# A change to a kernel

A Trainium2 kernel in raw Bass. Each change is traced through the code before it is run; then its result is given, and at the end why.

## The inputs

From the reference program:

~~~python
kernel_name = 'mk_vit_tower_postln_d1_tok_img1024_r4_a997c1'
~~~

The reference program's inputs, by name, type and shape:

~~~text
x: float32 [64, 3, 64, 64]
L0_tok_W: float32 [256, 768]
L0_tok_b: float32 [256]
L0_attn_Wq: float32 [256, 256]
L0_attn_Wk: float32 [256, 256]
L0_attn_Wv: float32 [256, 256]
L0_attn_Wo: float32 [256, 256]
L0_attn_lambda_q1: float32 [8]
L0_attn_lambda_k1: float32 [8]
L0_attn_lambda_q2: float32 [8]
L0_attn_lambda_k2: float32 [8]
L0_attn_subln_g: float32 [16]
L0_ffn_w_gate: int32 [768, 256]
L0_ffn_w_up: int32 [768, 256]
L0_ffn_w_down: int32 [256, 768]
~~~

## The kernel

This version passes the check below.

~~~python
from contextlib import ExitStack
import concourse.bass as bass
from concourse import mybir
import math
P = 128
F32 = mybir.dt.float32
F32R = mybir.dt.float32r
I32 = mybir.dt.int32
ALU = mybir.AluOpType
ACT = mybir.ActivationFunctionType
AX_X = mybir.AxisListType.X
DEPTH = 12
LAMBDA_INIT = 0.8 - 0.6 * math.exp(-0.3 * DEPTH)
EPS = 1e-5
WEIGHT_SCALE = 1.0 / 127.0
RSQRT_SEED = float(0x5F3759DF)
def vit_layer(nc, x, tok_w, wqkv, wo, w_gate, w_up, w_down, small, out):
    n_pairs, _, k_tok, pair_tokens = x.shape
    k_model, dim = wqkv.shape[1], wo.shape[2]
    k_hidden = w_down.shape[1] // dim
    hd = dim // 32
    vd = 2 * hd
    groups = 2 * n_pairs
    pairs8 = P // vd
    seq = P // pairs8
    images = P // seq
    tokens = groups * P
    chunk = 2 * P
    chunks = tokens // chunk
    tiles = chunk // P
    heads = dim // vd
    score_scale = float(hd) ** -0.5
    assert pairs8 == 8 and seq == 16 and k_model == 2 and dim == 256 and k_tok == k_hidden
    with ExitStack() as ctx:
        def sb(name, shape, dt=F32):
            return ctx.enter_context(nc.sbuf_tensor(name, shape, dt))
        def sem(name):
            return ctx.enter_context(nc.semaphore(name))
        small_sb = sb("small_sb", [P, small.shape[1]])
        part, at = {}, 0
        for name, width in small_parts(hd):
            part[name] = small_sb[:, at:at + width]
            at += width
        cos_sb, sin_sb, qmask, imask = part["cos"], part["sin"], part["query_mask"], part["image_mask"]
        ident, gain, tok_b = part["identity"], part["gain"], part["tok_b"]
        lam_in = part["lambdas"].rearrange("p (a d) -> p a d", a=4)
        gain_sb = sb("gain_sb", [P, 1])
        lam_prod = sb("lam_prod", [P, 2, hd])
        lam_sum = sb("lam_sum", [P, 2])
        lam_exp = sb("lam_exp", [P, 2])
        neg_lam = sb("neg_lam", [P, 1])
        ident_r = sb("ident_r", [P, P], F32R)
        ones = sb("ones", [P, 1])
        raw = [sb(f"raw{n}", [P, 1536]) for n in range(3)]
        tok_w_f = raw[0][:, :].rearrange("p (k m) -> p k m", k=k_tok)
        wqkv_f = raw[1][:, :].rearrange("p (k m) -> p k m", k=k_model)
        ffn_f = [raw[2][:, :], raw[0][:, :], raw[1][:, :]]
        ffn_i = [a.bitcast(I32) for a in ffn_f]
        wo_f = sb("wo_f", [P, k_model, dim])
        tok_w_hi, tok_w_lo = (sb(f"tok_w_{h}", [P, k_tok, dim], F32R) for h in ("hi", "lo"))
        wqkv_hi, wqkv_lo = (sb(f"wqkv_{h}", [P, k_model, 3 * dim], F32R) for h in ("hi", "lo"))
        wo_hi, wo_lo = (sb(f"wo_{h}", [P, k_model, dim], F32R) for h in ("hi", "lo"))
        ffn_hi, ffn_lo = ([sb(f"gate_{h}", [P, 1536], F32R), sb(f"up_{h}", [P, 1536], F32R), old[:].rearrange("p k m -> p (k m)")]
                          for h, old in (("hi", tok_w_hi), ("lo", tok_w_lo)))
        lo_abs = sb("lo_abs", [P, 768], mybir.dt.bfloat16)
        lo_sums = sb("lo_sums", [P, 6])
        lo_sum = sb("lo_sum", [P, 1])
        lo_flag = sb("lo_flag", [1, 1])
        x_f = sb("x_f", [P, 3, k_tok, pair_tokens])
        split_hi, split_lo = (sb(f"split_{h}", [P, 2 * k_tok * pair_tokens], F32R) for h in ("hi", "lo"))
        x_hi, x_lo = (a[:, :].rearrange("p (s k t) -> p s k t", s=2, k=k_tok) for a in (split_hi, split_lo))
        hid_hi, hid_lo = (a[:, :].rearrange("p (s j t) -> p s j t", s=2, j=k_hidden) for a in (split_hi, split_lo))
        hT_hi, hT_lo = (sb(f"hT_{h}", [P, k_model, tokens], F32R) for h in ("hi", "lo"))
        h1T_hi, h1T_lo = (sb(f"h1T_{h}", [P, k_model, tokens], F32R) for h in ("hi", "lo"))
        v_all = sb("v_all", [P, groups, dim])
        h1_all = sb("h1_all", [P, groups, dim])
        hT_f = sb("hT_f", [P, k_model, pair_tokens])
        qk_cos = sb("qk_cos", [P, 2 * dim])
        qk_sin = sb("qk_sin", [P, 2 * dim])
        qk_rot = sb("qk_rot", [P, 2 * dim])
        qx = sb("qx", [P, 2, images, pairs8, seq])
        kx = sb("kx", [P, 2, images, 2, seq])
        sc = sb("sc", [P, images, 2, 2, seq])
        w_diff = sb("w_diff", [P, 2, images, seq])
        row_max = sb("row_max", [P, images * 4])
        row_sum = sb("row_sum", [P, images * 4])
        row_inv = sb("row_inv", [P, images, 2, 2])
        wT = sb("wT", [P, 2 * P])
        wx = sb("wx", [P, 2, pairs8, images, seq])
        o_sq = sb("o_sq", [P, dim])
        var = sb("var", [P, heads + 1])
        rs_y = sb("rs_y", [P, heads + 1])
        rs_t = sb("rs_t", [P, heads + 1])
        o_norm = sb("o_norm", [P, dim])
        onT_f = sb("onT_f", [P, k_model, P])
        onT_hi, onT_lo = (sb(f"onT_{h}", [P, k_model, P], F32R) for h in ("hi", "lo"))
        h1T_f = sb("h1T_f", [P, k_model, P])
        stats = sb("stats", [P, 6])
        mv = sb("mv", [P, 2])
        scratch = x_f[:, :, :, :].rearrange("p n k t -> p (n k t)")
        silu_sb = scratch[:, 0:2 * chunk].rearrange("p (s t) -> p s t", s=2)
        hid_f = scratch[:, 2 * chunk:4 * chunk].rearrange("p (s t) -> p s t", s=2)
        z_res = scratch[:, 4 * chunk:8 * chunk].rearrange("p (s i t) -> p s i t", s=2, i=tiles)
        z_out = scratch[:, 8 * chunk:12 * chunk].rearrange("p (i t) -> p i t", i=4)
        z_stats = sb("z_stats", [P, tiles, 6])
        z_mv = sb("z_mv", [P, tiles, 2])
        z_var, z_root, z_tmp = sb("z_var", [P, tiles]), sb("z_root", [P, tiles]), sb("z_tmp", [P, tiles])
        bank = [ctx.enter_context(nc.psum_tensor(f"bank{n}", [P, 512], F32)) for n in range(8)]
        tok_ps = bank[0][:, :].rearrange("p (m t) -> p m t", m=k_model)
        qk_ps = bank[1][:, :]
        v_ps, h1T_ps = bank[2][:, 0:dim], bank[2][:, dim:2 * dim]
        qT_ps, kT_ps = bank[3][:, 0:dim], bank[3][:, dim:2 * dim]
        s_ps = bank[4][:, :]
        wT_ps = bank[5][:, 0:dim]
        o_ps = bank[7][:, 0:dim]
        beside_values = groups - 3
        onT_ps = [bank[7 if g < beside_values else 5][:, dim:2 * dim] for g in range(groups)]
        y_ps = [bank[{1: 0, 3: 1, 4: 3, 6: 3}.get(g, 6)][:, 0:dim] for g in range(groups)]
        def hidden_ps(n):
            return bank[n % 2 if n < taken else (0, 1, 3, 5)[(n - taken) % 4]]
        z_ps = [[bank[4][:, 0:dim], bank[4][:, dim:2 * dim] if c < chunks - 1 else bank[7][:, 0:dim]] for c in range(chunks)]
        halves, part_k = range(2), [slice(h * k_tok // 2, (h + 1) * k_tok // 2) for h in range(2)]
        x0_in, tok_w_in = ([sem(f"{what}_in{h}") for h in halves] for what in ("x0", "tok_w"))
        x_in = [sem(f"x_in{n}") for n in range(n_pairs)]
        small_in, wqkv_in, wo_in = sem("small_in"), sem("wqkv_in"), sem("wo_in")
        ffn_in = [sem(f"ffn_in{n}") for n in range(3)]
        gain_ready, lam_summed, lam_exped, kx_zeroed, ident_ready = (
            sem("gain_ready"), sem("lam_summed"), sem("lam_exped"), sem("kx_zeroed"), sem("ident_ready"))
        first_hi_ready, first_lo_ready = sem("first_hi_ready"), sem("first_lo_ready")
        wqkv_hi_ready, wqkv_lo_ready, wo_lo_ready = sem("wqkv_hi_ready"), sem("wqkv_lo_ready"), sem("wo_lo_ready")
        wo_scaled, wo_hi_ready = sem("wo_scaled"), sem("wo_hi_ready")
        ffn_hi_ready, ffn_lo_ready, lo_summed, lo_totalled, lo_flag_done, lo_flag_ready = (
            sem("ffn_hi_ready"), sem("ffn_lo_ready"), sem("lo_summed"), sem("lo_totalled"),
            sem("lo_flag_done"), sem("lo_flag_ready"))
        x_hi_ready, x_lo_ready = sem("x_hi_ready"), sem("x_lo_ready")
        tok_done, hT_f_ready, hT_hi_ready, hT_lo_ready = (
            sem("tok_done"), sem("hT_f_ready"), sem("hT_hi_ready"), sem("hT_lo_ready"))
        qkv_done, rope_done, v_saved, qkT_done, kx_ready, qx_ready = (
            sem("qkv_done"), sem("rope_done"), sem("v_saved"), sem("qkT_done"), sem("kx_ready"), sem("qx_ready"))
        s_done, s_shifted, e_ready, w_ready, wT_done, wT_saved, wx_ready, o_done = (
            sem("s_done"), sem("s_shifted"), sem("e_ready"), sem("w_ready"), sem("wT_done"),
            sem("wT_saved"), sem("wx_ready"), sem("o_done"))
        sq_ready, on_ready, onT_done, onT_f_ready, onT_hi_ready, onT_lo_ready, y_done, h1_ready = (
            sem("sq_ready"), sem("on_ready"), sem("onT_done"), sem("onT_f_ready"), sem("onT_hi_ready"),
            sem("onT_lo_ready"), sem("y_done"), sem("h1_ready"))
        h1T_done, h1T_f_ready, h1T_hi_ready, h1T_lo_ready = (
            sem("h1T_done"), sem("h1T_f_ready"), sem("h1T_hi_ready"), sem("h1T_lo_ready"))
        gate_up_done, silu_done, hid_f_ready, hid_hi_ready, hid_lo_ready, down_done, z_read, z_ready = (
            sem("gate_up_done"), sem("silu_done"), sem("hid_f_ready"), sem("hid_hi_ready"),
            sem("hid_lo_ready"), sem("down_done"), sem("z_read"), sem("z_ready"))
        stored = [sem(f"stored{n}") for n in range(4)]
        dve_own = sem("dve_own")
        act_own = sem("act_own")
        first_step, last_step = -3, groups + 3
        fork = groups - 2
        before = {8: (4, 5), 9: (8, 9), 10: (12, 13), 11: (16, 17)}
        after = {7: (0, 1, 2, 3), 8: (6, 7), 9: (10, 11), 10: (14, 15)}
        taken = 18
        down_at = {9: 0, 10: 1}
        assert groups == 8 and tiles == 2 and taken == (chunks - 1) * k_hidden
        def at_least(eng, semaphore, value):
            if value > 0:
                eng.wait_ge(semaphore, value)
        def exists(t):
            return 0 <= t < groups
        def cols(t):
            return slice(t * P, (t + 1) * P)
        def half_of(n):
            return n // 2, slice(n % 2 * 768, (n % 2 + 1) * 768)
        block = ctx.enter_context(nc.Block())
        @block.sync
        def _(sp):
            for h in halves:
                sp.dma_start(x_f[:, 0, part_k[h], :], x[0, :, part_k[h], :]).then_inc(x0_in[h], 16)
            sp.dma_start(small_sb[:, :], small).then_inc(small_in, 16)
            sp.dma_start(wqkv_f, wqkv).then_inc(wqkv_in, 16)
            sp.dma_start(x_f[:, 1, :, :], x[1]).then_inc(x_in[1], 16)
            sp.dma_start(wo_f[:, :, :], wo).then_inc(wo_in, 16)
            for n in range(2, n_pairs):
                if n == 3:
                    sp.wait_ge(first_lo_ready, 4)
                sp.dma_start(x_f[:, n % 3, :, :], x[n]).then_inc(x_in[n], 16)
            for n, w in enumerate((w_gate, w_up, w_down)):
                if n == 1:
                    sp.wait_ge(first_hi_ready, 4)
                    sp.wait_ge(first_lo_ready, 4)
                if n == 2:
                    sp.wait_ge(wqkv_hi_ready, 1)
                    sp.wait_ge(wqkv_lo_ready, 1)
                sp.dma_start(ffn_i[n], w).then_inc(ffn_in[n], 16)
            for n in range(groups):
                sp.wait_ge(z_ready, n + 1)
                sp.dma_start(out[n * P:(n + 1) * P, :], z_out[:, n % 4, :]).then_inc(stored[n % 4], 16)
            for n in range(4):
                sp.wait_ge(stored[n], 16 * (groups // 4))
        @block.gpsimd
        def _(pool):
            nc.gpsimd.memset(kx[:], 0.0).then_inc(kx_zeroed, 1)
            def minus(dst, a, b):
                return nc.gpsimd.tensor_tensor(dst, a, b, ALU.subtract)
            def patches_lo(p):
                pool.wait_ge(x_hi_ready, p)
                at_least(pool, tok_done, p - 1)
                minus(x_lo[:, p % 2], x_f[:, p % 3], x_hi[:, p % 2].bitcast(F32)).then_inc(x_lo_ready, 1)
            def norm_lo(g):
                pool.wait_ge(h1T_hi_ready, g + 1)
                minus(h1T_lo[:, :, cols(g)], h1T_f[:], h1T_hi[:, :, cols(g)].bitcast(F32)).then_inc(h1T_lo_ready, 1)
            patches_lo(1)
            for t in range(first_step, last_step + 1):
                if t == -1:
                    pool.wait_ge(wo_hi_ready, 1)
                    minus(wo_lo[:], wo_f[:], wo_hi[:].bitcast(F32)).then_inc(wo_lo_ready, 1)
                if exists(t - 3):
                    pool.wait_ge(onT_hi_ready, t - 2)
                    at_least(pool, y_done, t - 3)
                    minus(onT_lo[:], onT_f[:], onT_hi[:].bitcast(F32)).then_inc(onT_lo_ready, 1)
                if exists(t - 5) and t < groups:
                    norm_lo(t - 5)
                p = (t + 3) // 2
                if t % 2 == 1 and 1 <= p < n_pairs:
                    pool.wait_ge(hT_hi_ready, p + 1)
                    where = slice(p * 2 * P, (p + 1) * 2 * P)
                    minus(hT_lo[:, :, where], hT_f[:], hT_hi[:, :, where].bitcast(F32)).then_inc(hT_lo_ready, 1)
                p = (t + 5) // 2
                if t % 2 == 1 and 2 <= p < n_pairs:
                    patches_lo(p)
                n = t + 1
                if 0 <= n < 6:
                    w, piece = half_of(n)
                    pool.wait_ge(ffn_hi_ready, n + 1)
                    minus(ffn_lo[w][:, piece], ffn_f[w][:, piece], ffn_hi[w][:, piece].bitcast(F32)).then_inc(ffn_lo_ready, 1)
                if t >= groups - 1:
                    norm_lo(t - 4)
        @block.scalar
        def _(act):
            for h in halves:
                act.dma_start(tok_w_f[:, part_k[h], :], tok_w[:, part_k[h], :]).then_inc(tok_w_in[h], 16)
            flat = "p a b -> p (a b)"
            def copy(dst, src, **kw):
                return nc.scalar.activation(dst, src, ACT.Copy, **kw)
            for h in halves:
                act.wait_ge(x0_in[h], 16)
                copy(x_hi[:, 0, part_k[h]], x_f[:, 0, part_k[h]]).then_inc(first_hi_ready, 1)
                act.wait_ge(tok_w_in[h], 16)
                copy(tok_w_hi[:, part_k[h]], tok_w_f[:, part_k[h]]).then_inc(first_hi_ready, 1)
            act.wait_ge(small_in, 16)
            copy(ident_r[:], ident).then_inc(ident_ready, 1)
            act.wait_ge(wqkv_in, 16)
            copy(wqkv_hi[:], wqkv_f).then_inc(wqkv_hi_ready, 1)
            def patches_hi(p):
                act.wait_ge(x_in[p], 16)
                at_least(act, tok_done, p - 1)
                copy(x_hi[:, p % 2], x_f[:, p % 3]).then_inc(x_hi_ready, 1)
            patches_hi(1)
            def after_wo():
                act.wait_ge(wo_in, 16)
                act.wait_ge(gain_ready, 1)
                copy(wo_f[:], wo_f[:], scale=gain_sb[:, 0:1]).then_inc(wo_scaled, 1)
                act.wait_ge(wo_scaled, 1)
                copy(wo_hi[:], wo_f[:]).then_inc(wo_hi_ready, 1)
                act.wait_ge(lam_summed, 1)
                nc.scalar.activation(lam_exp[:, :], lam_sum[:, :], ACT.Exp).then_inc(lam_exped, 1)
            def silu(n):
                act.wait_ge(gate_up_done, n + 1)
                at_least(act, hid_f_ready, n - 1)
                nc.scalar.activation(silu_sb[:, n % 2, :], hidden_ps(n)[:, 0:chunk], ACT.Silu,
                                     scale=WEIGHT_SCALE).then_inc(silu_done, 1)
            def hidden_hi(n):
                c, j = n // k_hidden, n % k_hidden
                act.wait_ge(hid_f_ready, n + 1)
                at_least(act, down_done, (c - 1) * tiles)
                copy(hid_hi[:, c % 2, j, :], hid_f[:, n % 2, :]).then_inc(hid_hi_ready, 1)
            def squares(g):
                act.wait_ge(o_done, g + 1)
                at_least(act, on_ready, g)
                nc.scalar.activation(o_sq[:, :], o_ps, ACT.Square).then_inc(sq_ready, 1)
            def norm_hi(g):
                act.wait_ge(h1T_done, g + 1)
                at_least(act, h1T_lo_ready, g)
                h1T = h1T_ps.rearrange("p (k t) -> p k t", k=k_model)
                copy(h1T_f[:], h1T).then_inc(h1T_f_ready, 1)
                copy(h1T_hi[:, :, cols(g)], h1T).then_inc(h1T_hi_ready, 1)
            def normed_output_hi(g):
                if exists(g):
                    act.wait_ge(onT_done, g + 1)
                    at_least(act, onT_lo_ready, g)
                    at_least(act, y_done, g)
                    copy(onT_f[:].rearrange(flat), onT_ps[g]).then_inc(onT_f_ready, 1)
                    copy(onT_hi[:].rearrange(flat), onT_ps[g]).then_inc(onT_hi_ready, 1)
            for t in range(first_step, last_step + 1):
                if t < groups:
                    normed_output_hi(t - 3)
                if exists(t - 1):
                    act.wait_ge(wT_done, t)
                    at_least(act, wx_ready, t - 1)
                    copy(wT[:, :], wT_ps).then_inc(wT_saved, 1)
                if exists(t):
                    act.wait_ge(s_shifted, t + 1)
                    nc.scalar.activation(sc[:], sc[:], ACT.Exp, scale=score_scale).then_inc(e_ready, 1)
                if exists(t - 2):
                    squares(t - 2)
                if exists(t + 1):
                    act.wait_ge(qkT_done, t + 2)
                    at_least(act, s_done, t + 1)
                    if t == -1:
                        act.wait_ge(kx_zeroed, 1)
                    kT = kT_ps.rearrange("p (g m s) -> p g m s", g=2, m=images)
                    copy(kx[0:64, :, :, 0, :], kT[0:64])
                    copy(kx[64:128, :, :, 1, :], kT[64:128]).then_inc(kx_ready, 1)
                if t >= groups:
                    normed_output_hi(t - 3)
                if exists(t - 5) and groups - 2 <= t < groups:
                    norm_hi(t - 5)
                if exists(t + 1):
                    qT = qT_ps.rearrange("p (n s) -> p n s", s=seq)
                    for i in range(pairs8):
                        last = copy(qx[:, :, :, i, :].rearrange("p g m s -> p (g m) s"), qT, scale=qmask[:, i:i + 1])
                    last.then_inc(qx_ready, 1)
                p = (t + 3) // 2
                if t % 2 == 1 and p < n_pairs:
                    act.wait_ge(tok_done, p + 1)
                    if p == 0:
                        act.wait_ge(small_in, 16)
                    at_least(act, hT_lo_ready, p)
                    for k in range(k_model):
                        last = nc.scalar.activation(hT_f[:, k, :], tok_ps[:, k, :], ACT.Identity, bias=tok_b[:, k:k + 1])
                    last.then_inc(hT_f_ready, 1)
                    act.wait_ge(hT_f_ready, p + 1)
                    copy(hT_hi[:, :, p * 2 * P:(p + 1) * 2 * P], hT_f[:]).then_inc(hT_hi_ready, 1)
                if exists(t + 2):
                    act.wait_ge(qkv_done, t + 3)
                    copy(v_all[:, t + 2, :], v_ps).then_inc(v_saved, 1)
                if t == -2:
                    after_wo()
                for n in before.get(t, ()):
                    silu(n)
                for n in before.get(t, ()):
                    hidden_hi(n)
                for n in after.get(t, ()):
                    silu(n)
                    if n % 2 == 1 and n != after[t][-1]:
                        hidden_hi(n - 1)
                        hidden_hi(n)
                if exists(t - 5) and exists(t + 2):
                    norm_hi(t - 5)
                if t >= groups - 1:
                    norm_hi(t - 4)
                p = (t + 5) // 2
                if t % 2 == 1 and 2 <= p < n_pairs:
                    patches_hi(p)
                n = t + 1
                if 0 <= n < 6:
                    w, piece = half_of(n)
                    act.wait_ge(ffn_in[w], 16)
                    if w == 2:
                        act.wait_ge(tok_done, n_pairs)
                    copy(ffn_hi[w][:, piece], ffn_i[w][:, piece])
                    copy(ffn_f[w][:, piece], ffn_i[w][:, piece]).then_inc(ffn_hi_ready, 1)
                n = t
                if 0 <= n < 6:
                    w, piece = half_of(n)
                    act.wait_ge(ffn_lo_ready, n + 1)
                    at_least(act, lo_summed, n)
                    nc.scalar.activation(lo_abs[:, :], ffn_lo[w][:, piece].bitcast(F32), ACT.Abs,
                                         accum_out=lo_sums[:, n:n + 1]).then_inc(lo_summed, 1)
                for n in after.get(t, ())[-2:]:
                    hidden_hi(n)
            for n in range(taken, chunks * k_hidden):
                silu(n)
                if n > taken:
                    hidden_hi(n - 1)
            hidden_hi(chunks * k_hidden - 1)
        @block.vector
        def _(dve):
            marks = [0]
            def mark(ins):
                marks[0] += 1
                ins.then_inc(dve_own, 1)
                return marks[0]
            def need(n):
                dve.wait_ge(dve_own, n)
            def rsqrt(y, v, tmp):
                n = mark(nc.vector.tensor_scalar(y.bitcast(I32), v.bitcast(I32), 1, None, ALU.logical_shift_right))
                yield
                need(n)
                n = mark(nc.vector.tensor_scalar(y.bitcast(I32), y.bitcast(I32), -1.0, RSQRT_SEED, ALU.mult, ALU.add))
                for _ in range(3):
                    yield
                    need(n)
                    n = mark(nc.vector.scalar_tensor_tensor(tmp, y, -0.5, y, ALU.mult, ALU.mult))
                    yield
                    need(n)
                    n = mark(nc.vector.tensor_tensor(tmp, tmp, v, ALU.mult))
                    yield
                    need(n)
                    n = mark(nc.vector.scalar_tensor_tensor(y, tmp, 1.5, y, ALU.add, ALU.mult))
                need(n)
            def hidden(n):
                dve.wait_ge(silu_done, n + 1)
                at_least(dve, hid_hi_ready, n - 1)
                at_least(dve, hid_lo_ready, n - 1)
                nc.vector.tensor_tensor(hid_f[:, n % 2, :], silu_sb[:, n % 2, :], hidden_ps(n)[:, chunk:2 * chunk],
                                        ALU.mult).then_inc(hid_f_ready, 1)
            def hidden_lo(n):
                c, j = n // k_hidden, n % k_hidden
                dve.wait_ge(hid_hi_ready, n + 1)
                nc.vector.tensor_tensor(hid_lo[:, c % 2, j, :], hid_f[:, n % 2, :], hid_hi[:, c % 2, j, :].bitcast(F32),
                                        ALU.subtract).then_inc(hid_lo_ready, 1)
            def outputs(c):
                made = []
                for i in range(tiles):
                    g = c * tiles + i
                    dve.wait_ge(down_done, g + 1 if c == chunks - 1 else (c + 1) * tiles)
                    at_least(dve, z_ready, (c - 1) * tiles)
                    nc.vector.scalar_tensor_tensor(z_res[:, c % 2, i, :], z_ps[c][i], WEIGHT_SCALE * WEIGHT_SCALE,
                                                   h1_all[:, g, :], ALU.mult, ALU.add).then_inc(z_read, 1)
                    yield
                for i in range(tiles):
                    dve.wait_ge(z_read, c * tiles + i + 1)
                    made.append(mark(nc.vector.bn_stats(z_stats[:, i, :], z_res[:, c % 2, i, :])))
                yield
                for i in range(tiles):
                    need(made[i])
                    last = mark(nc.vector.bn_aggr(z_mv[:, i, :], z_stats[:, i, :]))
                yield
                need(last)
                last = mark(nc.vector.tensor_scalar(z_var[:, :], z_mv[:, :, 1], EPS, None, ALU.add))
                yield
                need(last)
                yield from rsqrt(z_root[:, :], z_var[:, :], z_tmp[:, :])
                for i in range(tiles):
                    g = c * tiles + i
                    at_least(dve, stored[g % 4], 16 * (g // 4))
                    nc.vector.tensor_scalar(z_out[:, g % 4, :], z_res[:, c % 2, i, :], z_mv[:, i, 0:1], z_root[:, i:i + 1],
                                            ALU.subtract, ALU.mult).then_inc(z_ready, 1)
                    yield
            def take(tiles_taken, *shadows):
                for first in range(0, len(tiles_taken), 2):
                    for operation in (hidden, hidden_lo):
                        for n in tiles_taken[first:first + 2]:
                            operation(n)
                            for other in shadows:
                                next(other, None)
                                next(other, None)
            for h in halves:
                dve.wait_ge(first_hi_ready, 2 * h + 1)
                nc.vector.tensor_tensor(x_lo[:, 0, part_k[h]], x_f[:, 0, part_k[h]], x_hi[:, 0, part_k[h]].bitcast(F32),
                                        ALU.subtract).then_inc(first_lo_ready, 1)
                dve.wait_ge(first_hi_ready, 2 * h + 2)
                nc.vector.tensor_tensor(tok_w_lo[:, part_k[h]], tok_w_f[:, part_k[h]], tok_w_hi[:, part_k[h]].bitcast(F32),
                                        ALU.subtract).then_inc(first_lo_ready, 1)
            dve.wait_ge(small_in, 16)
            nc.vector.tensor_scalar(gain_sb[:, :], gain, 1.0 - LAMBDA_INIT, None, ALU.mult).then_inc(gain_ready, 1)
            need(mark(nc.vector.tensor_tensor(lam_prod[:, :, :], lam_in[:, 0::2, :], lam_in[:, 1::2, :], ALU.mult)))
            nc.vector.tensor_reduce(lam_sum[:, :], lam_prod[:, :, :], AX_X, ALU.add).then_inc(lam_summed, 1)
            nc.vector.memset(ones[:, :], 1.0)
            dve.wait_ge(wqkv_hi_ready, 1)
            nc.vector.tensor_tensor(wqkv_lo[:], wqkv_f, wqkv_hi[:].bitcast(F32), ALU.subtract).then_inc(wqkv_lo_ready, 1)
            dve.wait_ge(hT_hi_ready, 1)
            nc.vector.tensor_tensor(hT_lo[:, :, 0:2 * P], hT_f[:], hT_hi[:, :, 0:2 * P].bitcast(F32),
                                    ALU.subtract).then_inc(hT_lo_ready, 1)
            ending = iter(())
            for t in range(first_step, last_step + 1):
                if t == 0:
                    dve.wait_ge(lam_exped, 1)
                    need(mark(nc.vector.tensor_tensor(neg_lam[:, :], lam_exp[:, 1:2], lam_exp[:, 0:1], ALU.subtract)))
                    need(mark(nc.vector.tensor_scalar(neg_lam[:, :], neg_lam[:, :], LAMBDA_INIT, None, ALU.subtract)))
                sc3 = sc[:].rearrange("p m g r s -> p (m g r) s")
                rms, norm = exists(t - 2), exists(t - 4)
                if t == fork:
                    dve.wait_ge(lo_summed, 6)
                    nc.vector.tensor_reduce(lo_sum[:, :], lo_sums[:, :], AX_X, ALU.add).then_inc(lo_totalled, 1)
                if exists(t):
                    dve.wait_ge(s_done, t + 1)
                    s3 = s_ps.rearrange("p (r s) -> p r s", s=seq)
                    max_made = mark(nc.vector.tensor_reduce(row_max[:, :], s3, AX_X, ALU.max))
                if norm:
                    dve.wait_ge(y_done, t - 3)
                    stats_made = mark(nc.vector.bn_stats(stats[:, :], y_ps[t - 4]))
                if exists(t):
                    need(max_made)
                    nc.vector.tensor_tensor(sc3, s3, row_max[:, :].unsqueeze(2).broadcast_to([P, images * 4, seq]),
                                            ALU.subtract).then_inc(s_shifted, 1)
                if t == fork:
                    dve.wait_ge(lo_flag_done, 1)
                    nc.vector.tensor_copy(lo_flag[:, :], hidden_ps(0)[0:1, 0:1]).then_inc(lo_flag_ready, 1)
                if exists(t):
                    dve.wait_ge(e_ready, t + 1)
                    made = mark(nc.vector.tensor_reduce(row_sum[:, :], sc3, AX_X, ALU.add))
                    need(made)
                    made = mark(nc.vector.reciprocal(row_inv[:].rearrange("p m g r -> p (m g r)"), row_sum[:, :]))
                    need(made)
                    made = mark(nc.vector.tensor_scalar(row_inv[:, :, :, 1], row_inv[:, :, :, 1], neg_lam[:, 0:1], None, ALU.mult))
                    need(made)
                    weights_made = mark(nc.vector.tensor_tensor(
                        sc3, sc3, row_inv[:].rearrange("p m g r -> p (m g r)").unsqueeze(2)
                        .broadcast_to([P, images * 4, seq]), ALU.mult))
                if exists(t):
                    need(weights_made)
                    at_least(dve, wT_done, t)
                    nc.vector.tensor_tensor(w_diff[:].rearrange("p g m s -> p m g s"), sc[:, :, :, 0, :], sc[:, :, :, 1, :],
                                            ALU.add).then_inc(w_ready, 1)
                used = slice(0 if rms else heads, heads + 1 if norm else heads)
                if rms:
                    dve.wait_ge(sq_ready, t - 1)
                    squares_made = mark(nc.vector.tensor_reduce(var[:, 0:heads], o_sq[:, :].rearrange("p (h d) -> p h d", d=vd),
                                                                AX_X, ALU.add))
                if norm:
                    need(stats_made)
                    norm_made = mark(nc.vector.bn_aggr(mv[:, :], stats[:, :]))
                if rms:
                    need(squares_made)
                    last = mark(nc.vector.tensor_scalar(var[:, 0:heads], var[:, 0:heads], 1.0 / vd, EPS, ALU.mult, ALU.add))
                if norm:
                    need(norm_made)
                    last = mark(nc.vector.tensor_scalar(var[:, heads:], mv[:, 1:2], EPS, None, ALU.add))
                root = iter(())
                if rms or norm:
                    need(last)
                    root = rsqrt(rs_y[:, used], var[:, used], rs_t[:, used])
                    next(root)
                if exists(t - 1):
                    dve.wait_ge(wT_saved, t)
                    at_least(dve, o_done, t - 1)
                    for m in range(images):
                        last = nc.vector.tensor_scalar(
                            wx[:, :, :, m, :].rearrange("p g i s -> p (g i) s"), wT[:, :].rearrange("p (n s) -> p n s", s=seq),
                            imask[:, m:m + 1], None, ALU.mult)
                        if m == images - 1:
                            last.then_inc(wx_ready, 1)
                        next(root, None)
                if t == last_step:
                    take(after[t - 1], root)
                elif t >= groups:
                    take(before[t], root, ending)
                for _ in root:
                    pass
                if rms:
                    at_least(dve, onT_done, t - 2)
                    nc.vector.tensor_tensor(o_norm[:, :].rearrange("p (h d) -> p h d", d=vd),
                                            o_ps.rearrange("p (h d) -> p h d", d=vd),
                                            rs_y[:, 0:heads].unsqueeze(2).broadcast_to([P, heads, vd]),
                                            ALU.mult).then_inc(on_ready, 1)
                if norm:
                    nc.vector.tensor_scalar(h1_all[:, t - 4, :], y_ps[t - 4], mv[:, 0:1], rs_y[:, heads:heads + 1],
                                            ALU.subtract, ALU.mult).then_inc(h1_ready, 1)
                if exists(t + 2):
                    dve.wait_ge(qkv_done, t + 3)
                    half = hd // 2
                    n = 2 * dim // hd
                    src = qk_ps.rearrange("p (n e j) -> p n e j", n=n, e=2)
                    sin_out = qk_sin[:, :].rearrange("p (n e j) -> p n e j", n=n, e=2)
                    sin_b = sin_sb.unsqueeze(1).broadcast_to([P, n, half])
                    nc.vector.scalar_tensor_tensor(sin_out[:, :, 0, :], src[:, :, 1, :], -1.0, sin_b, ALU.mult, ALU.mult)
                    next(root, None)
                    nc.vector.tensor_tensor(sin_out[:, :, 1, :], src[:, :, 0, :], sin_b, ALU.mult)
                    next(root, None)
                    made = mark(nc.vector.tensor_tensor(
                        qk_cos[:, :].rearrange("p (n d) -> p n d", n=n), qk_ps.rearrange("p (n d) -> p n d", n=n),
                        cos_sb.unsqueeze(1).broadcast_to([P, n, hd]), ALU.mult))
                    next(root, None)
                    need(made)
                    at_least(dve, qkT_done, t + 2)
                    nc.vector.tensor_tensor(qk_rot[:, :], qk_cos[:, :], qk_sin[:, :], ALU.add).then_inc(rope_done, 1)
                if t in down_at:
                    for _ in ending:
                        pass
                    ending = outputs(down_at[t])
                if t < groups:
                    take(before.get(t, ()))
                if t == last_step:
                    take(before[t], ending)
                elif t < last_step - 1:
                    take(after.get(t, ()), ending)
            for c in range(chunks - 2, chunks):
                if c == chunks - 1:
                    rest = range(taken, chunks * k_hidden)
                    for n in rest:
                        hidden(n)
                        next(ending, None)
                        if n > taken:
                            hidden_lo(n - 1)
                            next(ending, None)
                    hidden_lo(rest[-1])
                for _ in ending:
                    pass
                ending = outputs(c)
                next(ending)
                next(ending)
            for _ in ending:
                pass
        @block.tensor
        def _(pe):
            col_tiles = 4
            def tile_rows(c):
                return slice(c * P // col_tiles, (c + 1) * P // col_tiles)
            def tile_blocks(c):
                return slice(c * images // col_tiles, (c + 1) * images // col_tiles)
            def matmul(dst, a, b, first, last):
                return nc.tensor.matmul(dst, a, b, start=first, stop=last)
            def tokenise(p, feature_tiles):
                n = p % 2
                for m in feature_tiles:
                    for term, (w, patches) in enumerate(((tok_w_hi, x_hi), (tok_w_hi, x_lo), (tok_w_lo, x_hi))):
                        for k in range(k_tok):
                            if p == 0 and m == 0 and k % (k_tok // 2) == 0:
                                h = k // (k_tok // 2)
                                pe.wait_ge(first_lo_ready if term else first_hi_ready, 2 * h + (1 if term == 1 else 2))
                            last = matmul(tok_ps[:, m, :], w[:, k, m * P:(m + 1) * P], patches[:, n, k, :],
                                          term == 0 and k == 0, term == 2 and k == k_tok - 1)
                if feature_tiles[-1] == k_model - 1:
                    last.then_inc(tok_done, 1)
            def hidden(n, with_lo):
                c, j = n // k_hidden, n % k_hidden
                toks = slice(c * chunk, (c + 1) * chunk)
                if n == 1:
                    pe.wait_ge(h1_ready, 4)
                if j == 0:
                    pe.wait_ge(h1T_lo_ready, (c + 1) * tiles)
                if n == taken + 2:
                    pe.wait_ge(h1_ready, groups)
                    pe.wait_ge(onT_hi_ready, groups)
                else:
                    at_least(pe, hid_f_ready, n - 1 if n < taken + 2 else n - 3)
                for which in range(2):
                    dst = hidden_ps(n)[:, which * chunk:(which + 1) * chunk]
                    for k in range(k_model):
                        at = slice(k * k_hidden * P + j * P, k * k_hidden * P + (j + 1) * P)
                        w_hi, w_lo = ffn_hi[which][:, at], ffn_lo[which][:, at]
                        matmul(dst, w_hi, h1T_hi[:, k, toks], k == 0, False)
                        last = matmul(dst, w_hi, h1T_lo[:, k, toks], False, k == k_model - 1 and not with_lo)
                        if with_lo:
                            last = matmul(dst, w_lo, h1T_hi[:, k, toks], False, k == k_model - 1)
                last.then_inc(gate_up_done, 1)
            def down(c, with_lo):
                if c == 0:
                    pe.wait_ge(s_shifted, groups)
                if c == chunks - 1:
                    pe.wait_ge(on_ready, groups)
                at_least(pe, z_read, c * tiles)
                order = [(i, j) for i in range(tiles) for j in range(k_hidden)]
                if c == chunks - 1:
                    order = sorted(order, key=lambda step: step[1])
                for i, j in order:
                    pe.wait_ge(hid_lo_ready, c * k_hidden + j + 1)
                    w_hi, w_lo = (w[2][:, j * dim:(j + 1) * dim] for w in (ffn_hi, ffn_lo))
                    h_hi, h_lo = hid_hi[:, c % 2, j, cols(i)], hid_lo[:, c % 2, j, cols(i)]
                    matmul(z_ps[c][i], h_hi, w_hi, j == 0, False)
                    if with_lo:
                        matmul(z_ps[c][i], h_hi, w_lo, False, False)
                    last = matmul(z_ps[c][i], h_lo, w_hi, False, j == k_hidden - 1)
                    if j == k_hidden - 1:
                        last.then_inc(down_done, 1)
            def weighted_values(group):
                pe.wait_ge(wx_ready, group + 1)
                pe.wait_ge(v_saved, group + 1)
                at_least(pe, on_ready, group)
                at_least(pe, onT_hi_ready, min(group, beside_values))
                for g in range(2):
                    for i in range(pairs8):
                        col = (g * pairs8 + i) * vd
                        for c in range(col_tiles):
                            last = matmul(o_ps[tile_rows(c), col:col + vd],
                                          wx[:, g, i, tile_blocks(c), :].rearrange("p m s -> p (m s)"),
                                          v_all[:, group, col:col + vd], True, True)
                last.then_inc(o_done, 1)
            def norm_transposes(g):
                pe.wait_ge(h1_ready, g + 1)
                pe.wait_ge(v_saved, min(g + 8, groups))
                at_least(pe, h1T_hi_ready, g)
                for k in range(k_model):
                    last = nc.tensor.transpose(h1T_ps[:, k * P:(k + 1) * P], h1_all[:, g, k * P:(k + 1) * P], ident)
                last.then_inc(h1T_done, 1)
            def output_transposes(t):
                if exists(t - 3):
                    pe.wait_ge(on_ready, t - 2)
                    if t >= groups:
                        pe.wait_ge(wT_saved, groups)
                    at_least(pe, onT_hi_ready, t - 3)
                    for g in range(k_model):
                        last = nc.tensor.transpose(onT_ps[t - 3][:, g * P:(g + 1) * P], o_norm[:, g * P:(g + 1) * P], ident)
                    last.then_inc(onT_done, 1)
            def scores(t):
                if exists(t - 2) and not exists(t):
                    weighted_values(t - 2)
                if exists(t):
                    pe.wait_ge(qx_ready, t + 1)
                    pe.wait_ge(kx_ready, t + 1)
                    at_least(pe, s_shifted, t)
                    for m in range(images):
                        for g in range(2):
                            col = (m * 2 + g) * 2 * seq
                            for c in range(col_tiles):
                                last = matmul(s_ps[tile_rows(c), col:col + 2 * seq],
                                              qx[:, g, m, tile_blocks(c), :].rearrange("p i s -> p (i s)"),
                                              kx[:, g, m, :, :].rearrange("p r s -> p (r s)"), True, True)
                    last.then_inc(s_done, 1)
                if t < groups:
                    output_transposes(t)
                if exists(t - 1):
                    pe.wait_ge(w_ready, t)
                    at_least(pe, wT_saved, t - 1)
                    for g in range(2):
                        last = nc.tensor.transpose(wT_ps[:, g * P:(g + 1) * P],
                                                   w_diff[:, g, :, :].rearrange("p m s -> p (m s)"), ident)
                    last.then_inc(wT_done, 1)
                if exists(t - 2) and exists(t):
                    weighted_values(t - 2)
                if exists(t + 1):
                    pe.wait_ge(rope_done, t + 2)
                    at_least(pe, qx_ready, t + 1)
                    at_least(pe, kx_ready, t + 1)
                    for g in range(2):
                        nc.tensor.transpose(kT_ps[:, g * P:(g + 1) * P], qk_rot[:, dim + g * P:dim + (g + 1) * P], ident)
                        last = nc.tensor.transpose(qT_ps[:, g * P:(g + 1) * P], qk_rot[:, g * P:(g + 1) * P], ident)
                    last.then_inc(qkT_done, 1)
            def projections(t):
                p = (t + 3) // 2
                if t % 2 == 1 and p < n_pairs:
                    at_least(pe, hT_f_ready, p)
                    tokenise(p, (0, 1) if p == 0 else (1,))
                if exists(t + 2):
                    pe.wait_ge(hT_lo_ready, (t + 2) // 2 + 1)
                    at_least(pe, rope_done, t + 2)
                    at_least(pe, v_saved, t + 2)
                    at_least(pe, h1T_hi_ready, t - 5)
                    if t == -2:
                        pe.wait_ge(wqkv_hi_ready, 1)
                        pe.wait_ge(wqkv_lo_ready, 1)
                    at = cols(t + 2)
                    for ps, part_of in ((qk_ps, slice(0, 2 * dim)), (v_ps, slice(2 * dim, 3 * dim))):
                        for k in range(k_model):
                            matmul(ps, hT_hi[:, k, at], wqkv_hi[:, k, part_of], k == 0, False)
                            matmul(ps, hT_hi[:, k, at], wqkv_lo[:, k, part_of], False, False)
                            last = matmul(ps, hT_lo[:, k, at], wqkv_hi[:, k, part_of], False, k == k_model - 1)
                    last.then_inc(qkv_done, 1)
                p = (t + 4) // 2
                if t % 2 == 0 and 1 <= p < n_pairs:
                    pe.wait_ge(hT_f_ready, p)
                    pe.wait_ge(x_hi_ready, p)
                    pe.wait_ge(x_lo_ready, p)
                    tokenise(p, (0,))
            def output_projection(t):
                if exists(t - 3):
                    pe.wait_ge(onT_lo_ready, t - 2)
                    at_least(pe, h1_ready, {4: 0, 5: 1, 6: 0, 7: 0, 8: 3, 9: 5, 10: 6}.get(t, t - 3))
                    if t == 6:
                        pe.wait_ge(rope_done, groups)
                    if t == 7:
                        pe.wait_ge(qx_ready, groups)
                    if t == 3:
                        pe.wait_ge(wo_lo_ready, 1)
                        pe.wait_ge(ident_ready, 1)
                    for k in range(k_model):
                        matmul(y_ps[t - 3], onT_hi[:, k, :], wo_hi[:, k, :], k == 0, False)
                        matmul(y_ps[t - 3], onT_hi[:, k, :], wo_lo[:, k, :], False, False)
                        matmul(y_ps[t - 3], onT_lo[:, k, :], wo_hi[:, k, :], False, False)
                    for k in range(k_model):
                        dst = y_ps[t - 3][:, k * P:(k + 1) * P]
                        matmul(dst, hT_hi[:, k, cols(t - 3)], ident_r[:, :], False, False)
                        last = matmul(dst, hT_lo[:, k, cols(t - 3)], ident_r[:, :], False, k == k_model - 1)
                    last.then_inc(y_done, 1)
            for t in range(first_step, fork):
                scores(t)
                projections(t)
                output_projection(t)
                if exists(t - 5):
                    norm_transposes(t - 5)
            scores(fork)
            pe.wait_ge(lo_totalled, 1)
            pe.wait_ge(h1_ready, 2)
            nc.tensor.matmul(hidden_ps(0)[0:1, 0:1], lo_sum[:, :], ones[:, :], start=True, stop=True).then_inc(lo_flag_done, 1)
            norm_transposes(fork - 5)
            pe.wait_ge(lo_flag_ready, 1)
            any_lo = pe.value_load(lo_flag[:, :].bitcast(I32))
            def rest(with_lo):
                for t in range(fork, last_step + 1):
                    if t > fork:
                        scores(t)
                        if t >= groups:
                            output_transposes(t)
                        if t < groups:
                            norm_transposes(t - 5)
                    for n in before.get(t, ()):
                        hidden(n, with_lo)
                    output_projection(t)
                    if t in down_at:
                        down(down_at[t], with_lo)
                    for n in after.get(t, ()):
                        hidden(n, with_lo)
                    if t >= groups - 1:
                        norm_transposes(t - 4)
                down(chunks - 2, with_lo)
                for n in range(taken, chunks * k_hidden):
                    hidden(n, with_lo)
                down(chunks - 1, with_lo)
            with pe.If(any_lo != 0):
                rest(True)
            with pe.Else():
                rest(False)
def small_parts(hd):
    return (("cos", hd), ("sin", hd // 2), ("query_mask", 8), ("image_mask", 8), ("identity", P),
            ("gain", 1), ("tok_b", 2), ("lambdas", 4 * hd))
def layout(x, W, b, Wq, Wk, Wv, Wo, lq1, lk1, lq2, lk2, g, wg, wu, wd):
    import numpy as np
    patch, hd, seq = 16, 8, 16
    n, c, hh, ww = x.shape
    h, w = hh // patch, ww // patch
    feats = c * patch * patch
    dim = W.shape[0]
    asc = np.ascontiguousarray
    xt = x.reshape(n, c, h, patch, w, patch).transpose(1, 3, 5, 0, 2, 4).reshape(feats // P, P, n * h * w)
    xt = xt.reshape(feats // P, P, -1, 2 * P).transpose(2, 1, 0, 3)
    wt = W.reshape(dim, patch, patch, c).transpose(3, 1, 2, 0).reshape(feats // P, P, dim).transpose(1, 0, 2)
    def tiles(m):
        return m.reshape(-1, P, m.shape[1]).transpose(1, 0, 2)
    def heads(m):
        return m.reshape(dim, 2, 8, 2, hd // 2, 2).transpose(0, 1, 3, 2, 5, 4).reshape(dim, dim)
    qkv = tiles(np.concatenate([heads(Wq), heads(Wk), Wv], axis=1))
    lam = np.broadcast_to(np.concatenate([lq1, lk1, lq2, lk2])[None, :], (P, 4 * hd))
    freq = np.float32(1.0) / np.float32(0.0001) ** (np.float32(2.0) * np.arange(hd // 2, dtype=np.float32) / np.float32(hd))
    ang = (np.arange(P) % seq).astype(np.float32)[:, None] * freq.astype(np.float32)[None, :]
    cos = np.cos(ang.astype(np.float64)).astype(np.float32)
    sin = np.sin(ang.astype(np.float64)).astype(np.float32)
    part = np.arange(P)
    eight = np.arange(8)
    query_mask = ((part % 64) // hd)[:, None] == eight[None, :]
    image_mask = (part // seq)[:, None] == eight[None, :]
    parts = {"cos": np.concatenate([cos, cos], axis=1), "sin": sin, "query_mask": query_mask, "image_mask": image_mask,
             "identity": np.eye(P), "gain": np.tile(g, P // g.shape[0])[:, None], "tok_b": b.reshape(-1, P).T,
             "lambdas": lam}
    small = np.concatenate([parts[name].astype(np.float32) for name, _ in small_parts(hd)], axis=1)
    def flat(m):
        return asc(tiles(m).reshape(P, -1))
    return {
        "x": asc(xt), "tok_w": asc(wt), "wqkv": asc(qkv), "wo": asc(tiles(Wo)),
        "w_gate": flat(wg.T), "w_up": flat(wu.T), "w_down": flat(wd.T), "small": asc(small),
    }
def kernel(x, L0_tok_W, L0_tok_b, L0_attn_Wq, L0_attn_Wk, L0_attn_Wv, L0_attn_Wo, L0_attn_lambda_q1,
           L0_attn_lambda_k1, L0_attn_lambda_q2, L0_attn_lambda_k2, L0_attn_subln_g, L0_ffn_w_gate,
           L0_ffn_w_up, L0_ffn_w_down):
    import numpy as np
    import concourse.bacc as bacc
    from concourse.bass_utils import run_bass_kernel_spmd
    given = [np.asarray(a) for a in (x, L0_tok_W, L0_tok_b, L0_attn_Wq, L0_attn_Wk, L0_attn_Wv, L0_attn_Wo,
                                     L0_attn_lambda_q1, L0_attn_lambda_k1, L0_attn_lambda_q2,
                                     L0_attn_lambda_k2, L0_attn_subln_g, L0_ffn_w_gate, L0_ffn_w_up,
                                     L0_ffn_w_down)]
    arrays = {f"in_{k}": v for k, v in layout(*given).items()}
    nc = bacc.Bacc("TRN2", target_bir_lowering=False, num_devices=1)
    args = [nc.dram_tensor(k, v.shape, mybir.dt.from_np(v.dtype), kind="ExternalInput").ap() for k, v in arrays.items()]
    n_tokens, dim = x.shape[0] * 16, L0_tok_W.shape[0]
    args.append(nc.dram_tensor("out_tokens", (n_tokens, dim), F32, kind="ExternalOutput").ap())
    vit_layer(nc, *args)
    r = run_bass_kernel_spmd(nc, [arrays], core_ids=[0])
    return r.results[0]["out_tokens"].reshape(x.shape[0], 16, dim)
~~~

## The check

Each version is built for the chip and then run in the instruction-level simulator with its race detector on. The run must end, and the outputs must be finite and agree with the reference within bounds. A version can fail by a data race, a semaphore race, a deadlock, NaN or inf, wrong values, a read of memory that it has not written, or a refusal by the build. The simulator fills memory that was never written with NaN and refuses most reads of bytes that still belong to an earlier tile. The race detector takes semaphore waits and drains, with what follows from them, as order. Queue order serves between TensorE's matmuls and transposes, except in the row-tile case below; on another engine it does not order a compute instruction's write after an earlier compute instruction's read, whatever the distance. It also counts as data races, when nothing orders them, two engines on one PSUM bank and 32-partition quadrant, reads included; two matmuls from different row tiles of one tiling mode into one bank and quadrant; and two Pool instructions in which different Q7 cores both read or both write the same 16 partitions, the cores being counted from each operand's start partition. A wait on an engine's compute instruction covers its earlier compute instructions. Most reads of SBUF or PSUM bytes last written under another tensor's name are refused, padding included.

## Change 1, to the kernel above

~~~diff
--- before.py
+++ after.py
@@ -113,8 +113,10 @@
         s_ps = bank[4][:, :]
         wT_ps = bank[5][:, 0:dim]
         o_ps = bank[7][:, 0:dim]
+        first_step, last_step = -3, groups + 3
+        fork = groups - 2
         beside_values = groups - 3
-        onT_ps = [bank[7 if g < beside_values else 5][:, dim:2 * dim] for g in range(groups)]
+        onT_ps = [bank[7 if fork - 3 <= g < beside_values else 5][:, dim:2 * dim] for g in range(groups)]
         y_ps = [bank[{1: 0, 3: 1, 4: 3, 6: 3}.get(g, 6)][:, 0:dim] for g in range(groups)]
         def hidden_ps(n):
             return bank[n % 2 if n < taken else (0, 1, 3, 5)[(n - taken) % 4]]
@@ -151,8 +153,6 @@
         stored = [sem(f"stored{n}") for n in range(4)]
         dve_own = sem("dve_own")
         act_own = sem("act_own")
-        first_step, last_step = -3, groups + 3
-        fork = groups - 2
         before = {8: (4, 5), 9: (8, 9), 10: (12, 13), 11: (16, 17)}
         after = {7: (0, 1, 2, 3), 8: (6, 7), 9: (10, 11), 10: (14, 15)}
         taken = 18
@@ -288,7 +288,7 @@
                     copy(onT_f[:].rearrange(flat), onT_ps[g]).then_inc(onT_f_ready, 1)
                     copy(onT_hi[:].rearrange(flat), onT_ps[g]).then_inc(onT_hi_ready, 1)
             for t in range(first_step, last_step + 1):
-                if t < groups:
+                if fork <= t < groups:
                     normed_output_hi(t - 3)
                 if exists(t - 1):
                     act.wait_ge(wT_done, t)
@@ -307,7 +307,7 @@
                     kT = kT_ps.rearrange("p (g m s) -> p g m s", g=2, m=images)
                     copy(kx[0:64, :, :, 0, :], kT[0:64])
                     copy(kx[64:128, :, :, 1, :], kT[64:128]).then_inc(kx_ready, 1)
-                if t >= groups:
+                if not fork <= t < groups:
                     normed_output_hi(t - 3)
                 if exists(t - 5) and groups - 2 <= t < groups:
                     norm_hi(t - 5)
@@ -674,8 +674,8 @@
             def output_transposes(t):
                 if exists(t - 3):
                     pe.wait_ge(on_ready, t - 2)
-                    if t >= groups:
-                        pe.wait_ge(wT_saved, groups)
+                    if not fork <= t < groups:
+                        pe.wait_ge(wT_saved, min(t, groups))
                     at_least(pe, onT_hi_ready, t - 3)
                     for g in range(k_model):
                         last = nc.tensor.transpose(onT_ps[t - 3][:, g * P:(g + 1) * P], o_norm[:, g * P:(g + 1) * P], ident)
@@ -695,10 +695,11 @@
                                               qx[:, g, m, tile_blocks(c), :].rearrange("p i s -> p (i s)"),
                                               kx[:, g, m, :, :].rearrange("p r s -> p (r s)"), True, True)
                     last.then_inc(s_done, 1)
-                if t < groups:
+                if fork <= t < groups:
                     output_transposes(t)
                 if exists(t - 1):
                     pe.wait_ge(w_ready, t)
+                    at_least(pe, onT_hi_ready, min(t - 4, fork - 3))
                     at_least(pe, wT_saved, t - 1)
                     for g in range(2):
                         last = nc.tensor.transpose(wT_ps[:, g * P:(g + 1) * P],
@@ -762,6 +763,7 @@
                     last.then_inc(y_done, 1)
             for t in range(first_step, fork):
                 scores(t)
+                output_transposes(t)
                 projections(t)
                 output_projection(t)
                 if exists(t - 5):
~~~

### Trace

1. Hunks in the diff's order.
 - Hunk 1: `first_step`, `last_step` and `fork` move up. `onT_ps` now takes bank 7 columns 256:512 only for `fork - 3 <= g < beside_values`, otherwise bank 5 columns 256:512.
 - Hunk 2: the old definitions of the three constants go.
 - Hunk 3: ACT calls `normed_output_hi(t - 3)` at the head of the step only for `fork <= t < groups`.
 - Hunk 4: on all other steps ACT calls it after the kx copies.
 - Hunk 5: in `output_transposes`, PE waits `wT_saved >= min(t, groups)` when t is outside [fork, groups).
 - Hunk 6: the call of `output_transposes` inside `scores` is kept only for `fork <= t < groups`, and the wT transposes gain `at_least(pe, onT_hi_ready, min(t - 4, fork - 3))`.
 - Hunk 7: the pre-fork PE loop calls `output_transposes(t)` after `scores(t)`.

2. Constants and names. `assert groups == 8`, so `first_step` is -3, `last_step` is 11, `fork` is 6 and `beside_values` is 5. `groups` is set at the top of the function, so the moved lines have what they need. `heads`, `before` and `after` do not depend on the moved lines. This closes.

3. Banks of `onT_ps`. Old: g = 0..4 in bank 7, g = 5..7 in bank 5. New: g = 3, 4 in bank 7; g = 0, 1, 2 and 5, 6, 7 in bank 5. Bank 5 columns 0:256 hold `wT_ps`. Bank 7 columns 0:256 hold `o_ps`. So for g = 0, 1, 2 the partner in the bank is now wT, not o. All onT tiles are 256 fp32 columns, so they fit the bank beside the partner.

4. Does every group still get exactly one transpose on PE? Group t - 3 is done at t = 3, 4, 5 by the new call in the pre-fork loop, at t = 6 by `scores(fork)`, at t = 7 inside `scores(t)`, and at t = 8, 9, 10 by `if t >= groups: output_transposes(t)` in `rest`. None is doubled and none is lost. On ACT, `if fork <= t < groups` and `if not fork <= t < groups` are complementary, so each g is copied once too.

5. Bank 5 guards for g = 0, 1, 2. At t = 3 the transposes of onT 0 wait `wT_saved >= min(3, 8) = 3`, that is, ACT has copied wT of groups 0, 1 and 2, and wT group 2 is the one PE transposed in this same step (`exists(t - 1)`, `w_ready >= 3`). So ACT's read of wT is over before PE writes onT into the bank. In the other direction, at t = 5 the wT transposes of group 4 wait `onT_hi_ready >= min(1, 3) = 1`, so the copy of onT 0 has ended. At t = 4 the value is 0 and no wait is made there. Is wT of group 3 at t = 4 then written while ACT reads onT 0? The remaining orderings would be those of `weighted_values`, and its waits need a look in any case, since its place relative to the transposes has moved.

6. `weighted_values(group)` carries, unchanged:
 `at_least(pe, on_ready, group)`
 `at_least(pe, onT_hi_ready, min(group, beside_values))`.
 It protects bank 7 from the time when onT of group - 1 lay there. It is called in `scores(t)` with group = t - 2.
 - t = 2: group 0, both waits are for 0 and are skipped.
 - t = 3: group 1, `on_ready >= 1` and `onT_hi_ready >= 1`.
 - t = 4: group 2, `onT_hi_ready >= 2`.

7. Who raises `onT_hi_ready` to 1? The only increment is in `normed_output_hi(g)` on ACT: `copy(onT_hi[:].rearrange(flat), onT_ps[g]).then_inc(onT_hi_ready, 1)`. For g = 0 it comes after `act.wait_ge(onT_done, 1)`. The only increment of `onT_done` is `last.then_inc(onT_done, 1)` in `output_transposes`, and for g = 0 that needs t = 3.

8. Where does `output_transposes(3)` stand on the PE queue? Old order at t = 3: score matmuls of group 3, `output_transposes(3)`, wT transposes of group 2, `weighted_values(1)`. There `onT_done` reached 1 before PE waited for `onT_hi_ready >= 1`. New order: 3 < fork, so the call within `scores(3)` is skipped. PE issues the score matmuls, the wT transposes of group 2, then `weighted_values(1)` because `exists(1) and exists(3)`. Only after `scores(3)` returns does the loop issue `output_transposes(3)`.

9. Running the semaphores at t = 3 on PE.
 - `qx_ready >= 4`, `kx_ready >= 4`: ACT's step t = 2 supplies both (`exists(t + 1)`, group 3).
 - `s_shifted >= 3`: DVE step 2 supplies it.
 - `w_ready >= 3`: DVE step 2 supplies it, and `wT_saved >= 2` comes from ACT at its step 2. The added wait has value min(-1, 3) and is skipped.
 - `weighted_values(1)`: `wx_ready >= 2` is from DVE step 2, `v_saved >= 2` long met, and `on_ready >= 1` is from DVE step 2, whose `rms` is true for group 0.
 - `onT_hi_ready >= 1`: the semaphore is 0, and stays 0, because `onT_done` is 0.
 PE stops there. Its instructions are taken in order through the sequencer, so the transposes of onT 0 behind the wait cannot be issued. The Trainium skill grants TensorE only a LDWEIGHTS pull-ahead and says matmuls start in program order.

10. Could another engine break the circle? ACT at t = 3 copies wT of group 2, does exp of group 3, squares of group 1 waits `o_done >= 2`, which is that very `weighted_values(1)`. ACT therefore stops even before its `normed_output_hi(0)`. DVE at t = 3 reaches `sq_ready >= 2` and stops. Pool at t = 3 waits `onT_hi_ready >= 1`. No engine can move.

11. So there is also a second arm of the cycle: moving ACT's copy after `squares(t - 2)` makes ACT need `o_done >= 2` before it can raise `onT_hi_ready`, while the matmuls that raise `o_done` need `onT_hi_ready >= 1`. Even with PE's transposes placed earlier, this arm would hold.

12. Anything met sooner? For t <= 2 no onT tile is written or read, the new `at_least` has a non-positive value, and ACT's moved call does nothing. The orders up to t = 2 are those of the earlier version. The open question of step 5 concerns t = 4, which is never reached.

13. Weighing. The bank moves and the new wT guards build without new operands, and nothing before t = 3 differs in effect. At t = 3 a stale wait in `weighted_values` asks for a copy whose source transposes now come later on the same queue. It holds on every schedule, and no earlier race is opened by the diff. The forecast is a hang at PE's `weighted_values(1)`.

Verdict before the run: it deadlocks (chance of passing: 2 in 100).

### Result

The version deadlocked.

~~~text
DeadlockException: Deadlock detected!
simulate(): machine quiescent with 46 timeline(s) still parked — deadlock:
  core 0 I-114: parked on SemWait { wait: SyncWait { sync_type: semaphore, id: 156, ant_name: Some("onT_hi_ready"), wait_mode: sem_ge_imm, wait_value: Some(1), wait_reg: None }, receive_overhead_ns: 35 }
  core 0 I-2136: parked on SemWait { wait: SyncWait { sync_type: semaphore, id: 156, ant_name: Some("onT_hi_ready"), wait_mode: sem_ge_imm, wait_value: Some(1), wait_reg: None }, receive_overhead_ns: 29 }
[cut]
~~~

## Trying a fix

Steps 8 and 9 found this: `onT_hi_ready` with wait value 1 is PE's stop in `weighted_values(1)`; the cut list names no engines. Bank 7 now holds only onT 3 and 4, so groups up to 3 need no such wait; dropping it opens step 11's arm too.

~~~diff
--- before.py
+++ after.py
@@ -656,5 +656,5 @@
                 pe.wait_ge(v_saved, group + 1)
                 at_least(pe, on_ready, group)
-                at_least(pe, onT_hi_ready, min(group, beside_values))
+                at_least(pe, onT_hi_ready, min(group, beside_values) if group > fork - 3 else 0)
                 for g in range(2):
                     for i in range(pairs8):
~~~

PE passes groups 1 to 3 and reaches the transposes after `scores(t)`; from group 4 the old counts stay. `on_ready` still guards `o_ps`. The hidden risk is bank 5 at t = 4, where `min(t - 4, fork - 3)` is 0. However, the score matmuls wait `qx_ready >= 5`, and ACT's query copies for that follow its read of onT 0, so that read is covered; the same holds at t = 5 and 6. A pass is likely. Chance of passing: 91 in 100.

The patched version passed the check.

The run confirms that the hang is gone and that no race shows, bank 5 at t = 4 included; the patched version was not run on a chip. The patch cures the fault and gives up no overlap and no part of the change. "Bank 7 now holds only onT 3 and 4" is true of the onT tiles alone: `o_ps` lies there too. Putting the transposes and copies back early would not mend it by itself: at t = 3 `output_transposes` waits for `wT_saved >= 3`, and the wT transposes of group 2, which that count needs, would then stand behind the wait on PE's queue. Two printed lines carry wait value 1 on `onT_hi_ready`: besides PE's stop, Pool's wait of step 10 has that value.

## Why change 1 failed

The rule comes from the code's wait order: a queue must not wait for what its own later instruction has to bring about. Before the change, the onT transposes stood before `weighted_values` on PE, and ACT copied at the head of its step, ahead of `squares`.

On a chip the same unsatisfiable wait would hang; the Trainium skill's page "Debugging Trainium Hangs" lists this as a cause. Not run there.

The trace in hindsight. The forecast was right, and by the real cause: steps 7 to 9 decided it, and step 11 rightly adds ACT's arm.

Step 5 is false where it says "The remaining orderings would be those of `weighted_values`". At t = 4 the order before wT of group 3 comes from `pe.wait_ge(qx_ready, t + 1)`, here 5: ACT's qx copies of group 4 follow `normed_output_hi(0)` in its step 3. Likewise at t = 5 the onT just written is onT 1, which `qx_ready >= 6` covers; the quoted `onT_hi_ready >= 1` covers onT 0 only.

That doubt is closed by the code, and the patched version keeps those lines and passes.

To carry over. When a change moves a producer later on an engine's queue, recheck every wait that now stands before it on the same queue: none may need, directly or through other engines, what that producer brings about. When a buffer changes bank, recheck which waits guarded the old bank.
